# A change to a kernel

A Trainium2 kernel in raw Bass. Each change is traced through the code before it is run; then its result is given, and at the end why.

## The inputs

From the reference program:

~~~python
kernel_name = 'mk_adaln_d1_jaxref_r4_8c4e5a'
~~~

The reference program's inputs, by name, type and shape:

~~~text
L0_attn_x: float32 [8, 1024, 256]
L0_attn_Wq_w: float32 [256, 256]
L0_attn_Wq_b: float32 [256]
L0_attn_Wk_w: float32 [256, 256]
L0_attn_Wk_b: float32 [256]
L0_attn_Wv_w: float32 [256, 256]
L0_attn_Wv_b: float32 [256]
L0_attn_Wo_w: float32 [256, 256]
L0_attn_Wo_b: float32 [256]
L0_ffn_W_fc: float32 [1024, 256]
L0_ffn_W_proj: float32 [256, 1024]
L0_c: float32 [8, 256]
L0_wmod: float32 [256, 1536]
~~~

## The kernel

This version passes the check below. Parts that the changes do not touch are left out, as marked.

~~~python
from contextlib import ExitStack
import concourse.bass as bass
from concourse import mybir
F32 = mybir.dt.float32
BF16 = mybir.dt.bfloat16
ACT = mybir.ActivationFunctionType
ALU = mybir.AluOpType
AX_X = mybir.AxisListType.X
B, S, D, H, DK = 8, 1024, 256, 16, 16
FF = 4 * D
P = 128
NB = S // P
NT = D // P
NF = FF // P
QH = 4
NQ = H // QH
BANK = 512
# ... lines 18 to 23 left out
NPROD = 6
KROWS = NPROD * DK
MROWS = 2 * NB
# ... lines 27 to 41 left out
TRI = 3
# ... lines 43 to 46 left out
LAG_R, LAG_E, LAG_P = 5, 6, 7
LAST = NUNIT + 14
LB = B - 1
TILES = [[(_h, 0, 0, 1), (_h, 2, 0, 3), (_h, 3, 0, 4)] for _h in range(QH)]
TILES.append([(_h, 1, 0, 2) for _h in range(QH)])
FIRST_TILES = len(TILES)
for _h in range(QH):
    TILES += [[(_h, 7, 0, 8)], [(_h, 4, 4, 1), (_h, 6, 0, 7)], [(_h, 5, 0, 6), (_h, 4, 0, 2)]]
TILES.append([(_h, 4, 2, 2) for _h in range(QH)])
SLOT_OF = {5: 0, 4: 6, 6: 11, 7: 18, 0: 26, 2: 27, 3: 30, 1: 34}
# ... lines 57 to 62 stand in the diff
SECOND_AT = {2: 3, 3: 3, 4: 3, 5: 3, 6: 3, 7: 3}
SECOND_TURN = 8
OUT_AT = 7
FRONT = {(2, 3): ('T1', 0), (1, 0): ('T1', 1), (1, 3): ('T1', 2), (5, 0): ('T1', 3), (3, 3): ('QK', 0), (5, 3): ('QK', 1), (6, 0): ('QK', 2), (13, 0): ('QK', 3), (15, 0): ('QK', 4), (16, 3): ('QK', 5), (17, 0): ('QK', 6), (15, 3): ('V', 0), (19, 3): ('QK', 7), (24, 0): ('V', 1), (21, 3): ('V', 2), (29, 0): ('V', 3), (35, 0): ('BH', 0), (35, 3): ('BT', 0)}
# ... lines 67 to 90 left out
    b, at = divmod(n, PERIOD)
# ... lines 92 to 112 left out
        at = sum(sum(table[k]) for k in table if k < q)
# ... lines 114 to 122 left out
CHUNK_END = [ends_of(table_of(r)) for r in range(LB)]
LN2_AT = {13: (0, 1), 14: (2, 3, 4, 5), 15: (6, 7)}
# ... lines 125 to 131 stand in the diff
for _n in range(LAST):
    for _piece in placed(_n):
# ... lines 134 to 140 left out
QK_NO = {p: k for k, p in enumerate(sorted((p for p in PIECE_NO if p[0] == "QK"), key=PIECE_NO.get))}
# ... lines 142 to 147 left out
        at = BEGIN_TILES + sum(BEGIN_AT[k] for k in BEGIN_AT if k < n)
# ... lines 149 to 151 left out
        at = sum(table[k] for k in table if k < s)
# ... lines 153 to 171 left out
for _n in range(LAST):
    if 0 <= _n - LAG_R < NUNIT:
        for _k in range(2):
            RING_NO["r", _n - LAG_R, _k] = len(RING_NO)
    for _g, _k in tiles_of(_n):
# ... lines 177 to 182 stand in the diff
        return 0, range(NB // 2, NB)
    if 0 <= n < NUNIT and g + 1 < NG and s == (TURN_AT if g else SECOND_TURN):
# ... lines 185 to 192 left out
def mixed(n):
    return 0 <= n - LAG_P < NUNIT and (n - LAG_P) % NU == MIXED
def piece_first(n):
# ... lines 196 to 202 stand in the diff
        turn = ("turn", *turn_of(*turns(n))) if turns(n) else None
        begin = [p[0], st[0]] if piece_first(n) else [st[0], p[0]]
        steps.append([*begin, st[1], p[1], *([] if late_turn(n) else [turn]), st[2], p[2], st[3], p[3], *([turn] if late_turn(n) else [])])
    steps.append(TAIL)
    for order in steps:
        for item in order:
# ... lines 209 to 215 left out
    out, at = [], 0
# ... lines 217 to 220 left out
C_ID, C_MQ, C_MT, C_SEL, C_DS, C_U, C_AB, C_8, C_OH = 0, 128, 256, 384, 390, 428, 466, 470, 480
# ... lines 222 to 230 left out
        for part in range(3):
# ... lines 232 to 262 left out
def build(nc, x, wqT, wkT, wvT, woT, bq, bk, bv, bo, wfcT, wprojT, cT, wmod, consts, out):
    gate_dram = nc.dram_tensor("gate_scratch", (B, 2 * D), F32).ap()
    part_dram = [nc.dram_tensor(f"{n}_parts", (2, D, NPROD, S), BF16).ap() for n in "qk"]
    levels = spike_levels()
    with ExitStack() as ctx:
        def sb(name, shape, dt=F32):
            return ctx.enter_context(nc.sbuf_tensor(name, shape, dt))
        def sem(name):
            return ctx.enter_context(nc.semaphore(name))
        e = sb("e", [P, ES, QH, BANK])
        q_st = sb("q_st", [P, 2, QH, S], BF16)
        k_st = sb("k_st", [P, 2, QH, S], BF16)
        m_sb = sb("m_sb", [P, S], BF16)
        v1 = sb("v1", [P, 2, NB, H, VW])
        x_in = sb("x_in", [P, NB, D])
# ... lines 278 to 287 left out
        w_q, w_k, w_v, w_o = (sb(n, [P, NT, D]) for n in ("w_q", "w_k", "w_v", "w_o"))
# ... lines 289 to 296 left out
        negmax = sb("negmax", [P, SLOTS, QH])
        maxp = sb("maxp", [P, SLOTS, 2, QH], BF16)
        b_qk = sb("b_qk", [P, 2, NT])
        b_out = sb("b_out", [P, D], BF16)
        one = sb("one", [P, 1], BF16)
        gates = sb("gates", [P, 2, D])
        modc = sb("modc", [P, 2, 2 * NT, B])
        ln_stats = sb("ln_stats", [P, NB, 6])
        mv1, mv2 = sb("mv1", [P, NB, 2]), sb("mv2", [P, NB, 2])
        rstd1, rstd2 = sb("rstd1", [P, NB]), sb("rstd2", [P, NB])
        ln_a = sb("ln_a", [P, NB])
        ln_b = sb("ln_b", [P, NB])
        eps = sb("eps", [P, 1])
        ab = sb("ab", [P, 4])
        id_f = sb("id_f", [P, P])
        id_b = sb("id_b", [P, P], BF16)
        mask_q = sb("mask_q", [P, P], BF16)
        sel = sb("sel", [P, 2 * TRI], BF16)
        d_ones = sb("d_ones", [P, 31 + 2 * TRI])
        u_ind = sb("u_ind", [P, NB - 2 + 32])
        eight = sb("eight", [P, NB])
        suf_p = o_t[:, 0:BANK].rearrange("p (h c) -> p h c", h=H)
# ... lines 319 to 325 stand in the diff
        b_h = ef[0:32, 7936:7936 + D // 2].bitcast(BF16)
        first_f = ef[:, 8192:8192 + 8 * BANK].rearrange("p (k n) -> p k n", k=8)
        def parts_of(no):
            if 2 <= no < 8:
                home = (tok, x_res, hT2)[no // 2 - 1]
                flat = home[:, :, :].rearrange("p a n -> p (a n)").bitcast(BF16)
                return flat[:, 3 * BANK * (no % 2):3 * BANK * (no % 2 + 1)].rearrange("p (k n) -> p k n", k=3)
            return qk_p[:, no % 2, :, :]
        def whole_of(no):
            return first_f[:, no, :] if no < 8 else qk_f[:, no % 2, :]
        ring = [ctx.enter_context(nc.psum_tensor(f"ring{i}", [P, 2 * BANK], F32)) for i in range(2)]
# ... lines 337 to 347 stand in the diff
            sem(n) for n in ("d_ready", "r_log", "r_exp", "r_newton", "r_hi", "r_rest", "r_mid", "rp_ready"))
        e2_done, pv_done, pv_evac, o_rec = (sem(n) for n in ("e2_done", "pv_done", "pv_evac", "o_rec"))
        max_hi, max_lo, turn_ready, turned = (sem(n) for n in ("max_hi", "max_lo", "turn_ready", "turned"))
        m_in = [sem(f"m_head{hh}_in") for hh in range(QH)]
        first_m_in = [[sem(f"first_m{half}_head{hh}_in") for hh in range(QH)] for half in range(2)]
        stack = [sem("stack0"), sem("stack1")]
        split_mid, split_rest, split_lo = (sem(n) for n in ("split_mid", "split_rest", "split_lo"))
        stored = [sem("stored0"), sem("stored1")]
        bias_step, own_evac = sem("bias_step"), sem("own_evac")
        xin_in, back_ready, cols_ready = (sem(n) for n in ("xin_in", "back_ready", "cols_ready"))
        gate_in = [sem("attention_gate_in"), sem("ffn_gate_in")]
        res_in = [sem(f"res{c}_in") for c in range(4)]
        x2_ready = sem("x2_ready")
        stats1_done, aggr1, log1, exp1_done, newton1 = (
            sem(n) for n in ("stats1_done", "aggr1", "log1", "exp1_done", "newton1"))
        stats2_done, aggr2, log2, exp2_done, newton2 = (
            sem(n) for n in ("stats2_done", "aggr2", "log2", "exp2_done", "newton2"))
        xn1 = [sem("xn1_first"), sem("xn1_second")]
        xn2 = [sem("xn2_first"), sem("xn2_second")]
        squared, lif, fin, out_stored = (sem(n) for n in ("squared", "lif", "fin", "out_stored"))
        zeroed = sem("zeroed")
        first_stack = [sem(f"first_stack{hh}") for hh in range(QH)]
        last_sum, last_step, last_fin, last_stored = (sem(n) for n in ("last_sum", "last_step", "last_fin", "last_stored"))
        back_sum, back_evac = sem("back_sum"), sem("back_evac")
# ... lines 372 to 379 left out
        def last_bank(no):
            return ring[(no // 2 + 1 + RING_NO["o", NG - 1, 1]) % 2][:, BANK * (no % 2):BANK * (no % 2) + D]
        def piece_done(eng, *piece):
            if piece in OWN_NO:
                eng.wait_ge(own_evac, OWN_NO[piece] + 1)
            else:
# ... lines 386 to 391 stand in the diff
            return r == LB - 1 and CHUNK_END[r][c] + 1 >= PERIOD
        def counted(r, c):
# ... lines 394 to 396 left out
        def _(sp):
            x_rows = x.rearrange("b (t p) d -> p b t d", p=P)
            o_rows = out.rearrange("b (t p) d -> p b t d", p=P)
            gate_rows = gate_dram.rearrange("b (a n) -> b a n", a=2)
            def load_x(r):
                sp.dma_start(x_in[:, :, :], x_rows[:, r, :, :]).then_inc(xin_in, 16)
            def store_parts(r, n):
                no = QK_NO["QK", r, n]
                ot, t, half = n // 4, n // 2 % 2, n % 2
                sp.wait_ge(split_lo, no + 1)
                for at, copies, part, of in (QP, KP)[t]:
                    src = parts_of(no)[:, part:part + of, :]
                    if of < copies:
                        src = src.to_broadcast([P, copies, BANK])
                    sp.dma_start(part_dram[t][r % 2, P * ot:P * ot + P, at:at + copies, BANK * half:BANK * half + BANK],
                                 src).then_inc(stored[no % 2], 16)
            def load_stacks(g):
# ... lines 414 to 421 stand in the diff
                                 dram[b % 2, f0:f0 + QH * DK, :, :].rearrange("(h d) a n -> (d a) h n", h=QH)).then_inc(stack[g % 2], 16)
            def load_maxima(g, blocks):
                sp.wait_ge(turned, turn_no(g, blocks) + 1)
                own = slice(P * blocks[0], P * blocks[-1] + P)
# ... lines 426 to 458 stand in the diff
                if n < NUNIT and n % NU == 0 and n // NU + 1 < NG:
                    load_stacks(n // NU + 1)
                if n == 10:
                    sp.dma_start(w_fc[:, :, :], wfcT.rearrange("(k p) n -> p k n", p=P)).then_inc(ffn_in, 16)
                    sp.dma_start(w_proj[:, :, :], wprojT.rearrange("(f p) n -> p f n", p=P)).then_inc(ffn_in, 16)
                if n < NUNIT and s == 26 and b + 2 < B:
# ... lines 465 to 471 left out
                for r, q in backs(n):
                    if q == 4 and r < LB or q == 20 - PERIOD and r == LB:
                        if r:
                            piece_done(sp, "O", r - 1, 3)
                        else:
                            sp.wait_ge(gates_stored, 16)
# ... lines 478 to 510 left out
        def _(pe):
# ... lines 512 to 525 left out
            def turn(ps, src, n):
                half, ft = n // NT, n % NT
# ... lines 528 to 538 left out
            def piece(item):
# ... lines 540 to 544 left out
                elif kind == "QK":
                    ot, t, half = n // 4, n // 2 % 2, n % 2
# ... lines 547 to 553 left out
                elif kind == "BH":
                    piece_done(pe, "V", r, 3)
                    for j in range(1, NB):
                        own = slice(32 * (j % 4), 32 * (j % 4) + 32)
# ... lines 558 to 585 left out
            def quantum(n, r, c, i, f):
                if n % TRI == 0 or n > NUNIT:
                    pe.wait_ge(r_newton, 2 * (min(n, NUNIT) // TRI - 1) + 1)
# ... lines 589 to 592 left out
                mm = pe.matmul(sums[:, HALF:HALF + D], gT[:, f, P * i:P * i + P], w_proj[:, f, :],
                               start=(n > NUNIT and f == 0), stop=(f == NF - 1), skip_group_check=True)
                if f == NF - 1:
                    mm.then_inc(back_sum, 1)
            def maxima(g, k):
# ... lines 598 to 603 stand in the diff
                for hh, i, first, count in TILES[k]:
                    q = q_st[0:KROWS, g % 2, hh, P * i:P * i + P]
                    c, end, shift, diag = off, off + P * count, P * first - off, off + P * (i - first)
                    while c < end:
                        stop = min(end, (c // BANK + 1) * BANK)
                        own = c <= diag < stop
                        mm = pe.matmul(slot[:, c:stop], q, k_st[0:KROWS, g % 2, hh, c + shift:stop + shift],
                                       start=True, stop=not own, skip_group_check=True)
                        if own:
                            mm = pe.matmul(slot[:, diag:diag + P], id_b[:, :], mask_q[:, :], start=False, stop=True, skip_group_check=True)
                        c = stop
                    off = end
                mm.then_inc(ring_ready, 1)
            def turn_maxima(g, blocks):
                view = score_bank("turn", *turn_of(g, blocks)).bitcast(BF16)
                pe.wait_ge(max_lo, turn_no(g, blocks) + 1)
                for i in blocks:
                    at = SLOT_OF[i]
                    mm = pe.transpose(view[0:QH * MROWS, P * i:P * i + P], maxp[:, at:at + NB, :, :].rearrange("p w a h -> p (w a h)"), id_b[:, :])
                mm.then_inc(turn_ready, 1)
# ... lines 624 to 668 left out
            def mixed_products(m):
                pe.wait_ge(pv_evac, 2 * (m // NU) + 1)
                strip, c = columns(MIXED)[1]
                strip_products(m, strip, c, True).then_inc(mixed_done, 1)
            def one_over_sums(m, pair):
                slot = ring_slot("r", m, pair)
                pe.wait_ge(rp_ready, m // TRI + 1)
                for c in range(2):
                    row = 2 * (m % TRI) + c
                    for i in range(2):
                        own = slice(32 * (2 * pair + i), 32 * (2 * pair + i) + 32)
# ... lines 680 to 682 left out
            def outputs(g, blocks):
                half = int(blocks[0] > 0)
                slot = ring_slot("o", g, half)
                pe.wait_ge(pv_evac, 2 * g + (2 if blocks[-1] == NB - 1 else 1))
                for i in blocks:
                    mm = pe.transpose(slot[:, P * i:P * i + P], o_t[:, P * i:P * i + P], id_f[:, :])
                mm.then_inc(ring_ready, 1)
            def columns_of(m):
# ... lines 691 to 726 stand in the diff
                tiles = tiles_of(n)
                places = {0: (), 1: (3,), 2: (0, 1), 3: (0, 1, 3), 4: (0, 1, 2, 3)}[len(tiles)]
# ... lines 729 to 734 stand in the diff
                    sum_unit(n - 1)
                if 0 <= n - LAG_R < NUNIT:
                    one_over_sums(n - LAG_R, 0)
                    one_over_sums(n - LAG_R, 1)
                if piece_first(n) and p[0]:
                    piece(p[0])
# ... lines 741 to 744 left out
                for hh in range(QH):
# ... lines 746 to 754 left out
                    if tile in at:
                        maxima(*at[tile])
                    if hh == 3 and turned_out(n):
                        outputs(*turned_out(n))
                    for item in single[hh]:
# ... lines 760 to 766 stand in the diff
                pe.wait_ge(squared, 16 * LB + 4 * c + 4)
                pe.wait_ge(ring_free, len(RING_NO) - (1 if c == 0 else 0))
# ... lines 769 to 788 left out
        def _(act):
            def rstd_guess(r, aggr, logged, exped, mv, ln_a, rstd, own=slice(0, NB)):
                act.wait_ge(aggr, r + 1)
                act.activation(ln_a[:, own], mv[:, own, 1], ACT.Ln, bias=eps[:, 0:1]).then_inc(logged, 1)
                act.wait_ge(logged, r + 1)
                act.activation(rstd[:, own], ln_a[:, own], ACT.Exp, scale=-0.5).then_inc(exped, 1)
# ... lines 795 to 797 left out
            def take(item):
                kind, r, n = item
                if item in OWN_NO:
                    return
                ps = score[SCORE_SLOT[item][0]][:, :]
                piece_full(act, *item)
                if kind == "T1":
                    modulate(ps, hT1, r, 0, n // NT, n % NT)
                elif kind == "QK":
                    no = QK_NO[item]
                    ot, t = n // 4, n // 2 % 2
                    if no >= 8:
                        act.wait_ge(split_lo, no - 1)
                        act.wait_ge(stored[no % 2], 48 * (no // 2))
                    act.activation(whole_of(no), ps, ACT.Identity, bias=b_qk[:, t, ot:ot + 1])
                    act.activation(parts_of(no)[:, 0, :], ps, ACT.Identity, bias=b_qk[:, t, ot:ot + 1]).then_inc(piece_evac, 1)
                elif kind == "V":
                    if r >= 2:
                        act.wait_ge(pv_done, blocks(PERIOD * (r - 1) + LAG_P - 1))
                    act.copy(v1[:, r % 2, 2 * n:2 * n + 2, :, 0:DK], ps.rearrange("p (i h d) -> p i h d", i=2, d=DK)).then_inc(piece_evac, 1)
                elif kind == "BH":
                    out_no = last_turned(PIECE_STEP[item])
                    if out_no is not None:
                        act.wait_ge(ring_ready, RING_NO["o", out_no, 0] + 1)
                    act.copy(suf_p[:, :, 0:VW], ps[:, 0:H * VW].rearrange("p (h c) -> p h c", h=H)).then_inc(piece_evac, 1)
                elif kind == "BT":
                    if r >= 2:
                        act.wait_ge(pv_evac, 2 * NQ * (r - 1))
                    act.copy(suf[:, r % 2, :, :], ps[:, 0:NQ * NB].rearrange("p (g i) -> p g i", g=NQ)).then_inc(piece_evac, 1)
                elif kind == "AT":
                    act.copy((last_h if r == LB else hT2)[:, n % NT, BANK * (n // NT):BANK * (n // NT) + BANK], ps).then_inc(piece_evac, 1)
                elif kind == "T2":
                    modulate(ps, last_h if r == LB else hT2, r, 1, n // NT, n % NT)
                elif kind == "F1":
                    pair = n % 4
                    if r == LB:
                        if n == 0:
                            act.wait_ge(mixed_done, NG)
                        act.wait_ge(pv_done, blocks(NUNIT + n // 4))
                    g = last_g[n // 4] if r == LB else gT
                    act.activation(g[:, 2 * pair:2 * pair + 2, :], ps.rearrange("p (f n) -> p f n", f=2), ACT.Relu).then_inc(piece_evac, 1)
# ... lines 839 to 843 left out
            def take_turned(g, blocks):
# ... lines 845 to 851 left out
                own = slice(P * blocks[0], P * blocks[-1] + P)
                act.copy(m_sb[0:QH * MROWS, own],
                         score[SCORE_SLOT[("turn", *turn_of(g, blocks))][0]][:, :].bitcast(BF16)[0:QH * MROWS, own]).then_inc(turned, 1)
            def first_exp(n, hh):
                if hh == 0 and n >= ES:
                    act.wait_ge(pv_done, blocks(n))
                if hh == 0 and mixed(n):
                    act.wait_ge(mixed_done, (n - LAG_P) // NU + 1)
                act.wait_ge(st_ready, QH * n + hh + 1)
                act.activation(e[:, n % ES, hh, :], score[SCORE_SLOT["st", n, hh][0]][:, :], ACT.Exp, scale=DK ** -0.5).then_inc(e1_done, 1)
# ... lines 862 to 865 left out
            def sum_log(t):
# ... lines 867 to 869 left out
                act.activation(r_a[:, :], sums[:, 0:HALF], ACT.Ln).then_inc(r_log, 1)
            def sum_exp(t):
# ... lines 872 to 893 stand in the diff
                t = n // TRI - 1
                inverse = n % TRI == 0 and 0 <= t < NUNIT // TRI
# ... lines 896 to 899 left out
                if inverse:
# ... lines 901 to 906 stand in the diff
                    if p[hh] and not (hh == 0 and piece_first(n)):
                        take(p[hh])
# ... lines 909 to 911 left out
                        take_sum(*item)
# ... lines 913 to 921 stand in the diff
                if s == max(LN2_AT) + 1 and 0 < b < B:
                    rstd_guess(b - 1, aggr2, log2, exp2_done, mv2, ln_a, rstd2)
# ... lines 924 to 928 left out
        def _(dve):
            def stats(src, to, i):
                return dve.bn_stats(to[:, i, :], src[:, i, :])
            def aggregate(r, done, to, mv, ln_b, aggr, tiles=range(NB)):
                dve.wait_ge(done, r + 1)
                dve.memset(ln_b[:, :], 0.0)
                for i in tiles:
                    ins = dve.bn_aggr(mv[:, i, :], to[:, i, :])
                ins.then_inc(aggr, 1)
            def newton(r, aggr, exped, own, mv, ln_b, rstd, at=slice(0, NB)):
                dve.wait_ge(aggr, r + 1)
                dve.wait_ge(exped, r + 1)
                dve.scalar_tensor_tensor(out=ln_b[:, at], in0=mv[:, at, 1], scalar=EPS, in1=rstd[:, at],
                                         op0=ALU.add, op1=ALU.mult).then_inc(own, 1)
                dve.wait_ge(own, 4 * r + 1)
                dve.tensor_tensor(ln_b[:, at], ln_b[:, at], rstd[:, at], ALU.mult).then_inc(own, 1)
                dve.wait_ge(own, 4 * r + 2)
                dve.tensor_scalar(ln_b[:, at], ln_b[:, at], -0.5, 1.5, ALU.mult, ALU.add).then_inc(own, 1)
                dve.wait_ge(own, 4 * r + 3)
                dve.tensor_tensor(rstd[:, at], ln_b[:, at], rstd[:, at], ALU.mult).then_inc(own, 1)
            def maxima(g, k):
                slot = ring[RING_NO["m", g, k] % 2]
                dve.wait_ge(ring_ready, RING_NO["m", g, k] + 1)
                hh, i, first, count = TILES[k][0]
                at, heads = SLOT_OF[i] + first, len({t[0] for t in TILES[k]})
                dve.tensor_reduce(negmax[:, at:at + NB // heads, hh:hh + heads].rearrange("p w h -> p h w"), slot[:, :].rearrange("p (h a n) -> p h a n", h=heads, n=P), AX_X,
                                  ALU.max, negate=True).then_inc(ring_free, 1)
                if g == 0 and k == FIRST_TILES - 1:
                    split_maxima(g, k, range(NB // 2))
                elif k == len(TILES) - 1:
                    split_maxima(g, k, range(0 if g else NB // 2, NB))
            def split_maxima(g, k, blocks):
                no = turn_no(g, blocks)
                own = slice(*HALF_SLOTS[blocks[0] // 4]) if g == 0 else slice(0, SLOTS)
# ... lines 963 to 1028 left out
            def last_stats(half):
                for i in range(4 * half, 4 * half + 4):
                    dve.wait_ge(x2_ready, 4 * LB + i // 2 + 1)
                    ins = dve.bn_stats(ln_stats[:, i, :], last_res(i))
# ... lines 1033 to 1044 left out
            def last_spikes(no):
# ... lines 1046 to 1050 left out
                for k in range(1, STEPS):
                    dve.wait_ge(last_step, STEPS * no + k)
                    dve.scalar_tensor_tensor(out=a, in0=ps, scalar=levels[k], in1=a, op0=ALU.is_gt, op1=ALU.add).then_inc(last_step, 1)
                dve.wait_ge(last_step, STEPS * no + STEPS)
                dve.tensor_tensor(a, a, gates[:, 1, :], ALU.mult).then_inc(last_fin, 1)
                dve.wait_ge(last_fin, 2 * no + 1)
                dve.tensor_tensor(a, a, last_res(no), ALU.add).then_inc(last_fin, 1)
            def normalise(r, tiles, src, mv, rstd, own, done):
                dve.wait_ge(own, 4 * r + 4)
                for i in tiles:
                    dve.tensor_scalar(x_in[:, i, :], src[:, i, :], mv[:, i, 0:1], rstd[:, i:i + 1], ALU.subtract, ALU.mult).then_inc(done, 1)
            def split_first(n):
                no = QK_NO["QK", 0, n]
                f, p3 = whole_of(no), parts_of(no)
                piece_done(dve, "QK", 0, n)
                dve.tensor_tensor(p3[:, 1, :], f, p3[:, 0, :], ALU.subtract).then_inc(split_mid, 1)
                dve.wait_ge(split_mid, no + 1)
# ... lines 1068 to 1112 stand in the diff
            dve.wait_ge(mod_own, 5)
# ... lines 1114 to 1145 stand in the diff
                if 0 <= n - LAG_P < NUNIT and (n - LAG_P) % NU in (MIXED, NU - 1):
                    take_products((n - LAG_P) // NU, int((n - LAG_P) % NU == NU - 1), n)
# ... lines 1148 to 1168 left out
                if 0 < b < B:
                    r = b - 1
                    if s in LN2_AT:
                        for i in LN2_AT[s]:
                            dve.wait_ge(x2_ready, 4 * r + i // 2 + 1)
                            ins = stats(x_res, ln_stats, i)
# ... lines 1175 to 1208 left out
        def _(pool):
            def normalise(r, tiles, src, mv, rstd, own, done):
                pool.wait_ge(own, 4 * r + 4)
                for i in tiles:
                    pool.tensor_scalar(x_in[:, i, :], src[:, i, :], mv[:, i, 0:1], rstd[:, i:i + 1], ALU.subtract, ALU.mult).then_inc(done, 1)
# ... lines 1214 to 1233 left out
            def count_spikes(r, c, k):
# ... lines 1235 to 1239 left out
                else:
# ... lines 1241 to 1244 left out
                    pool.tensor_tensor(acc[:, :], acc[:, :], below[:, :], ALU.add).then_inc(lif, 1)
            def split_inverses(t):
                part = r_p[:, t % 2, :]
                if t >= 2:
                    pool.wait_ge(ring_ready, RING_NO["r", TRI * (t - 1) - 1, 1] + 1)
                pool.wait_ge(r_newton, 2 * t + 2)
                pool.tensor_scalar(part, r_b[:, :], ab[:, 0:1], None, ALU.mult).then_inc(r_hi, 1)
                pool.wait_ge(r_hi, t + 1)
                pool.tensor_tensor(r_a[:, :], r_b[:, :], part, ALU.add).then_inc(r_rest, 1)
                pool.wait_ge(r_rest, t + 1)
                pool.tensor_scalar(part, r_a[:, :], ab[:, 1:2], None, ALU.mult).then_inc(r_mid, 1)
                pool.wait_ge(r_mid, t + 1)
# ... lines 1257 to 1271 stand in the diff
                if n % TRI == 0 and 0 <= t < NUNIT // TRI:
                    split_inverses(t)
# ... lines 1274 to 1276 left out
                for r, q in backs(n):
                    if r == LB:
                        continue
                    if q == CHUNK_END[r][0] - 4:
                        pool.wait_ge(gate_in[1], 16 * (r + 1))
                        pool.tensor_scalar(gates[:, 1, :], gates[:, 1, :], 0.2, None, ALU.mult).then_inc(back_ready, 1)
                    if q == max(LN2_AT) + 2:
                        normalise(r, range(4, NB), x_res, mv2, rstd2, newton2, xn2[1])
                    for c in range(4):
# ... lines 1286 to 1288 left out
                        if q == CHUNK_END[r][c] + 3:
# ... lines 1290 to 1292 left out
                            pool.tensor_tensor(a, a, gates[:, 1:2, :].to_broadcast([P, 2, D]), ALU.mult).then_inc(fin, 1)
                            pool.wait_ge(fin, 8 * r + 2 * c + 1)
# ... lines 1295 to 1301 stand in the diff
            pool.tensor_scalar(gates[:, 1, :], gates[:, 1, :], 0.2, None, ALU.mult).then_inc(back_ready, 1)
def kernel(**inputs):
# ... lines 1304 to 1323 left out
~~~

## The check

Each version is built for the chip and then run in the instruction-level simulator with its race detector on. The run must end, and the outputs must be finite and agree with the reference within bounds. A version can fail by a data race, a semaphore race, a deadlock, NaN or inf, wrong values, a read of memory that it has not written, or a refusal by the build. The simulator fills memory that was never written with NaN and refuses most reads of bytes that still belong to an earlier tile.

## Change 1, to the kernel above

~~~diff
--- before.py
+++ after.py
@@ -57,6 +57,7 @@
 HALF_SLOTS = [(26, 42), (0, 26)]
 SLOTS = 42
 TILES_AT = {1: 3, 2: 3, 3: 3, 4: 3, 5: 3, 6: 3}
+PAIRED = ()
 TURN_AT = 7
 BEGIN_TILES = 10
 BEGIN_AT = {0: 4, 1: 4}
@@ -125,7 +126,8 @@
 BACK_ENDED = [0]
 for _n in range(LAST):
     BACK_ENDED.append(BACK_ENDED[-1] + sum(len(sums_ended(_n, _k)) for _k in range(4)))
-PROLOGUE = [("T1", 0, n) for n in range(4)] + [("QK", 0, n) for n in range(8)] + [("V", 0, n) for n in range(2)]
+PROLOGUE = [("T1", 0, 0), ("T1", 0, 1), ("QK", 0, 0), ("QK", 0, 2), ("T1", 0, 2), ("T1", 0, 3), ("QK", 0, 1), ("QK", 0, 3)]
+PROLOGUE += [("QK", 0, n) for n in range(4, 8)] + [("V", 0, n) for n in range(2)]
 PIECE_NO = {}
 for _piece in PROLOGUE:
     PIECE_NO[_piece] = len(PIECE_NO)
@@ -177,6 +179,8 @@
         RING_NO["m", _g, _k] = len(RING_NO)
     if turned_out(_n):
         RING_NO["o", turned_out(_n)[0], int(turned_out(_n)[1][0] > 0)] = len(RING_NO)
+def first_no(r, half=0):
+    return r + 1 if r else half
 def turns(n):
     g, s = divmod(n, NU)
     if late_turn(n):
@@ -196,7 +200,7 @@
     return mixed(n) or n == max(BEGIN_AT) + 1
 def score_slots():
     out, held, at = {}, [None, None], 0
-    steps = [[*PROLOGUE[:12], ("turn", 0, 0), *PROLOGUE[12:]]]
+    steps = [[*PROLOGUE[:13], ("turn", 0, 0), *PROLOGUE[13:]]]
     for n in range(LAST):
         p = placed(n)
         st = [("st", n, hh) for hh in range(QH)] if n < NUNIT else [None] * QH
@@ -319,7 +323,7 @@
         ef = e[:, :, :, :].rearrange("p s h n -> p (s h n)")
         c_sb = ef[:, 0:C_END]
         c_T, c_e, c_s = (ef[:, 2048 + 64 * n:2048 + 64 * n + NT * B] for n in range(3))
-        gate_sb, gate_t, gate_u = (ef[0:B, 2560 + 2 * D * n:2560 + 2 * D * (n + 1)] for n in range(3))
+        gate_sb, gate_t, gate_u = (ef[0:B, 6 * QH * BANK + 2 * D * n:6 * QH * BANK + 2 * D * (n + 1)] for n in range(3))
         wmod_sb = ef[:, 4096:4096 + NT * 6 * D].rearrange("p (k n) -> p k n", k=NT)
         b_v = ef[:, 7200:7200 + NT]
         b_o, b_a = (ef[0:32, 7424 + D * n:7424 + D * (n + 1)] for n in range(2))
@@ -337,11 +341,12 @@
         score = [ctx.enter_context(nc.psum_tensor(f"score{i}", [P, BANK], F32)) for i in range(2)]
         sums = ctx.enter_context(nc.psum_tensor("sums", [P, BANK], F32))
         pv = ctx.enter_context(nc.psum_tensor("pv", [P, BANK], F32))
-        consts_in, weights_in, ffn_in = sem("consts_in"), sem("weights_in"), sem("ffn_in")
+        consts_in, qk_weights_in, weights_in, ffn_in = sem("consts_in"), sem("qk_weights_in"), sem("weights_in"), sem("ffn_in")
         mod_exp, mod_own, silu, mod_product, gates_made, gates_stored, ready, onehot = (
             sem(n) for n in ("mod_exp", "mod_own", "silu", "mod_product", "gates_made", "gates_stored", "ready", "onehot"))
-        mod_in, onehot_in = sem("mod_in"), sem("onehot_in")
-        mixed_done = sem("mixed_done")
+        c_in, mod_in, onehot_in = sem("c_in"), [sem("mod_first_in"), sem("mod_rest_in")], sem("onehot_in")
+        pv_cleared = sem("pv_cleared")
+        mixed_done, onehot_copied = sem("mixed_done"), sem("onehot_copied")
         st_ready, e1_done, piece_ready, piece_evac = (sem(n) for n in ("st_ready", "e1_done", "piece_ready", "piece_evac"))
         ring_ready, ring_free = sem("ring_ready"), sem("ring_free")
         d_ready, r_log, r_exp, r_newton, r_hi, r_rest, r_mid, rp_ready = (
@@ -386,6 +391,8 @@
                 eng.wait_ge(piece_evac, EVAC_NO[piece] + 1)
         def piece_full(eng, *piece):
             eng.wait_ge(piece_ready, PIECE_NO[piece] + 1)
+        def columns_bank(m):
+            return ring[0][:, 0:2 * NT * B] if m == 0 else pv[:, D:D + 2 * NT * B]
         def blocks(n):
             return n - LAG_P + 1
         def by_vector(r, c):
@@ -414,8 +421,7 @@
                 b, f0 = g // NQ, QH * DK * (g % NQ)
                 if g >= 2:
                     sp.wait_ge(st_ready, QH * NU * (g - 1))
-                for par in range(2):
-                    no = QK_NO["QK", b, 4 * (g % NQ // 2) + 2 + par]
+                for no in sorted(QK_NO["QK", b, 4 * (g % NQ // 2) + k] for k in range(4))[2:]:
                     sp.wait_ge(stored[no % 2], 48 * (no // 2 + 1))
                 for stacked, dram in ((q_st, part_dram[0]), (k_st, part_dram[1])):
                     sp.dma_start(stacked[0:KROWS, g % 2, :, :],
@@ -426,33 +432,47 @@
                 for hh in range(QH):
                     landed = m_in[hh] if g else first_m_in[blocks[0] // 4][hh]
                     sp.dma_start(q_st[KROWS:KROWS + MROWS, g % 2, hh, own], m_sb[hh:QH * MROWS:QH, own]).then_inc(landed, 16)
-            load_x(0)
-            sp.dma_start(c_T, cT).then_inc(mod_in, 16)
+            half = NB // 2
+            wmod_rows = wmod.rearrange("(k p) n -> p k n", p=P)
+            sp.dma_start(x_in[:, 0:half, :], x_rows[:, 0, 0:half, :]).then_inc(xin_in, 16)
+            sp.dma_start(c_T, cT).then_inc(c_in, 16)
+            sp.dma_start(wmod_sb[:, :, 0:2 * D], wmod_rows[:, :, 0:2 * D]).then_inc(mod_in[0], 16)
             sp.dma_start(c_sb[:, 0:C_OH], consts[:, 0:C_OH]).then_inc(consts_in, 16)
-            sp.dma_start(wmod_sb, wmod.rearrange("(k p) n -> p k n", p=P)).then_inc(mod_in, 16)
+            for t, w in ((w_q, wqT), (w_k, wkT)):
+                sp.dma_start(t[:, :, :], w.rearrange("(k p) n -> p k n", p=P)).then_inc(qk_weights_in, 16)
+            for n, v in enumerate((bq, bk)):
+                sp.dma_start(b_qk[:, n, :], v).then_inc(qk_weights_in, 16)
+            sp.dma_start(x_in[:, half:NB, :], x_rows[:, 0, half:NB, :]).then_inc(xin_in, 16)
             own = slice(KROWS, KROWS + MROWS)
             sp.dma_start(c_sb[own, C_OH:C_END], consts[own, C_OH:C_END]).then_inc(onehot_in, 16)
-            for t, w in ((w_q, wqT), (w_k, wkT), (w_v, wvT), (w_o, woT)):
+            sp.dma_start(wmod_sb[:, :, 2 * D:6 * D], wmod_rows[:, :, 2 * D:6 * D]).then_inc(mod_in[1], 16)
+            for t, w in ((w_v, wvT), (w_o, woT)):
                 sp.dma_start(t[:, :, :], w.rearrange("(k p) n -> p k n", p=P)).then_inc(weights_in, 16)
-            for n, v in enumerate((bq, bk)):
-                sp.dma_start(b_qk[:, n, :], v).then_inc(weights_in, 16)
             sp.dma_start(b_v, bv.rearrange("(n p) -> p n", p=P), allow_slow_non_contiguous=True).then_inc(weights_in, 16)
             sp.dma_start(b_o, bo.rearrange("(a n) -> a n", a=1).to_broadcast([32, D])).then_inc(weights_in, 16)
-            for n in range(4):
+            def first_stacks(part):
+                for par in range(2):
+                    sp.wait_ge(stored[par], 48 * (part + 1))
+                cols = slice(BANK * part, BANK * part + BANK)
+                for hh in range(QH):
+                    for stacked, dram in ((q_st, part_dram[0]), (k_st, part_dram[1])):
+                        sp.dma_start(stacked[0:KROWS, 0, hh, cols],
+                                     dram[0, DK * hh:DK * hh + DK, :, cols].rearrange("d a n -> (d a) n")).then_inc(first_stack[hh], 16)
+            for n in (0, 2):
                 store_parts(0, n)
-            for par in range(2):
-                sp.wait_ge(stored[par], 96)
-            for hh in range(QH):
-                for stacked, dram in ((q_st, part_dram[0]), (k_st, part_dram[1])):
-                    sp.dma_start(stacked[0:KROWS, 0, hh, :],
-                                 dram[0, DK * hh:DK * hh + DK, :, :].rearrange("d a n -> (d a) n")).then_inc(first_stack[hh], 16)
+            sp.wait_ge(onehot, 1)
+            one_hot = k_st[own, 0, 0, :].unsqueeze(1)
+            sp.dma_start(k_st[own, 0, 1:QH, :], one_hot.to_broadcast([MROWS, QH - 1, S])).then_inc(onehot_copied, 16)
+            sp.dma_start(k_st[own, 1, :, :], one_hot.to_broadcast([MROWS, QH, S])).then_inc(onehot_copied, 16)
+            first_stacks(0)
+            for n in (1, 3):
+                store_parts(0, n)
+            first_stacks(1)
+            load_maxima(0, range(NB // 2))
             sp.wait_ge(gates_made, 1)
             sp.dma_start(gate_dram, gate_sb).then_inc(gates_stored, 16)
-            for n in (4, 5):
-                store_parts(0, n)
-            load_maxima(0, range(NB // 2))
             load_x(1)
-            for n in (6, 7):
+            for n in (4, 5, 6, 7):
                 store_parts(0, n)
             def step(n):
                 b, s = divmod(n, PERIOD)
@@ -598,6 +618,8 @@
                 slot = ring_slot("m", g, k)
                 if g == 0 and k < QH:
                     pe.wait_ge(first_stack[k], 32)
+                elif g == 0 and k in range(FIRST_TILES, FIRST_TILES + 3 * QH, 3):
+                    pe.wait_ge(first_stack[(k - FIRST_TILES) // 3], 64)
                 elif g and k == 0:
                     pe.wait_ge(stack[g % 2], 32 * ((g + 1) // 2))
                 off = 0
@@ -691,36 +713,41 @@
                 for n in range(2 * NT):
                     at, col = B * n, 3 * D * m + P * n
                     for k in range(NT):
-                        mm = pe.matmul(ring[m][:, at:at + B], wmod_sb[:, k, col:col + P], c_s[:, B * k:B * k + B], start=(k == 0), stop=(k == NT - 1))
+                        mm = pe.matmul(columns_bank(m)[:, at:at + B], wmod_sb[:, k, col:col + P], c_s[:, B * k:B * k + B],
+                                       start=(k == 0), stop=(k == NT - 1), skip_group_check=True)
                 mm.then_inc(mod_product, 1)
-            pe.wait_ge(mod_in, 32)
+            pe.wait_ge(mod_in[0], 16)
             pe.wait_ge(silu, 1)
             columns_of(0)
             pe.wait_ge(ready, 1)
-            for item in PROLOGUE[:4]:
+            for item in PROLOGUE[:2]:
                 piece(item)
-            pe.wait_ge(weights_in, 128)
-            for item in PROLOGUE[4:8]:
+            pe.wait_ge(qk_weights_in, 64)
+            for item in PROLOGUE[2:8]:
                 piece(item)
+            pe.wait_ge(weights_in, 64)
             for k in range(NT):
-                mm = pe.matmul(pv[0:32, 0:D], b_v[:, k:k + 1].to_broadcast([P, 32]), w_o[:, k, :], start=(k == 0), stop=(k == NT - 1))
+                mm = pe.matmul(pv[0:32, 0:D], b_v[:, k:k + 1].to_broadcast([P, 32]), w_o[:, k, :], start=(k == 0), stop=(k == NT - 1), skip_group_check=True)
             mm.then_inc(mod_product, 1)
+            pe.wait_ge(mod_in[1], 16)
             for m in range(2):
                 col = 3 * D * m + 2 * D
                 for k in range(NT):
-                    mm = pe.matmul(ring[1][0:B, BANK + D * m:BANK + D * m + D], c_s[:, B * k:B * k + B], wmod_sb[:, k, col:col + D], start=(k == 0), stop=(k == NT - 1))
+                    mm = pe.matmul(sums[0:B, D * m:D * m + D], c_s[:, B * k:B * k + B], wmod_sb[:, k, col:col + D], start=(k == 0), stop=(k == NT - 1), skip_group_check=True)
             mm.then_inc(mod_product, 1)
+            for item in PROLOGUE[8:10]:
+                piece(item)
             columns_of(1)
-            for item in PROLOGUE[8:12]:
+            for item in PROLOGUE[10:12]:
                 piece(item)
-            pe.wait_ge(cols_ready, 2)
-            for k in range(BEGIN_TILES):
+            for k in range(FIRST_TILES):
                 maxima(0, k)
-                if k == FIRST_TILES:
-                    turn_maxima(0, range(NB // 2))
-                if k in (FIRST_TILES + 2, FIRST_TILES + 4):
-                    piece(PROLOGUE[12 + (k - FIRST_TILES - 2) // 2])
-            pe.wait_ge(onehot, 1)
+            piece(PROLOGUE[12])
+            turn_maxima(0, range(NB // 2))
+            piece(PROLOGUE[13])
+            for k in range(FIRST_TILES, BEGIN_TILES):
+                maxima(0, k)
+            pe.wait_ge(onehot_copied, 32)
             def step(n):
                 p = placed(n)
                 single = quanta(n)
@@ -729,6 +756,8 @@
                 if n == max(BEGIN_AT) + 1:
                     places = (-1, 1, 3)
                 at = {place: tile for place, tile in zip(places, tiles)}
+                if n == LAG_P:
+                    pe.wait_ge(pv_cleared, 1)
                 if 0 <= n - LAG_P < NUNIT:
                     products(n - LAG_P)
                 if 0 <= n - 1 < NUNIT:
@@ -760,7 +789,7 @@
                         quantum(n, *item)
                 if late_turn(n):
                     turn_maxima(*turns(n))
-            pe.wait_ge(bias_step, 6)
+            pe.wait_ge(gates_made, 1)
             for n in range(LAST):
                 step(n)
             def last_sums(c):
@@ -872,22 +901,26 @@
                 act.wait_ge(r_log, t + 1)
                 act.activation(r_a[:, :], r_a[:, :], ACT.Exp, scale=-1.0).then_inc(r_exp, 1)
             act.preload_act_table_set("natural_log_exp_and_others")
-            act.wait_ge(mod_in, 32)
+            act.wait_ge(c_in, 16)
             act.activation(c_e, c_T, ACT.Exp, scale=-1.0).then_inc(mod_exp, 1)
             act.wait_ge(ready, 1)
-            rstd_guess(0, aggr1, log1, exp1_done, mv1, ln_a, rstd1)
+            rstd_guess(first_no(0), aggr1, log1, exp1_done, mv1, ln_a, rstd1, slice(0, NB // 2))
+            act.copy(mask_q[:, :], c_sb[:, C_MQ:C_MQ + P])
+            act.copy(sel[:, :], c_sb[:, C_SEL:C_SEL + 2 * TRI])
+            act.copy(d_ones[:, :], c_sb[:, C_DS:C_DS + 31 + 2 * TRI])
+            act.copy(u_ind[:, :], c_sb[:, C_U:C_U + NB - 2 + 32])
+            act.copy(eight[:, :], c_sb[:, C_8:C_8 + NB])
+            act.copy(ab[:, :], c_sb[:, C_AB:C_AB + 4])
             act.wait_ge(cols_ready, 1)
-            for item in PROLOGUE[:4]:
+            for item in PROLOGUE[:2]:
                 take(item)
-            act.wait_ge(weights_in, 128)
-            for item in PROLOGUE[4:12]:
+            rstd_guess(first_no(0, 1), aggr1, log1, exp1_done, mv1, ln_a, rstd1, slice(NB // 2, NB))
+            act.wait_ge(qk_weights_in, 64)
+            for item in PROLOGUE[2:13]:
                 take(item)
             act.wait_ge(zeroed, 1)
             take_turned(0, range(NB // 2))
-            for item in PROLOGUE[12:]:
-                take(item)
-            act.wait_ge(gates_stored, 16)
-            act.wait_ge(cols_ready, 2)
+            take(PROLOGUE[13])
             def step(n):
                 b, s = divmod(n, PERIOD)
                 p = placed(n)
@@ -901,6 +934,12 @@
                     sum_exp(t)
                 if piece_first(n) and p[0]:
                     take(p[0])
+                if n == 1:
+                    act.wait_ge(cols_ready, 2)
+                if n == 3:
+                    act.wait_ge(bias_step, 5)
+                if n == 6:
+                    act.wait_ge(gates_stored, 16)
                 for hh in range(QH):
                     if n < NUNIT:
                         first_exp(n, hh)
@@ -913,9 +952,9 @@
                 if late_turn(n):
                     take_turned(*turns(n))
                 if s == 34 and b + 2 < B:
-                    rstd_guess(b + 2, aggr1, log1, exp1_done, mv1, ln_a, rstd1)
+                    rstd_guess(first_no(b + 2), aggr1, log1, exp1_done, mv1, ln_a, rstd1)
                 if n == 6:
-                    rstd_guess(1, aggr1, log1, exp1_done, mv1, ln_a, rstd1)
+                    rstd_guess(first_no(1), aggr1, log1, exp1_done, mv1, ln_a, rstd1)
                 for half in range(2):
                     if n == NUNIT + LATE_NORM[half][0]:
                         rstd_guess(LB + half, aggr2, log2, exp2_done, mv2, ln_a, rstd2, slice(4 * half, 4 * half + 4))
@@ -1068,45 +1107,47 @@
                 dve.tensor_tensor(f, f, p3[:, 0, :], ALU.subtract).then_inc(split_rest, 1)
                 dve.wait_ge(split_rest, no + 1)
                 dve.tensor_tensor(p3[:, 2, :], f, p3[:, 1, :], ALU.subtract).then_inc(split_lo, 1)
+            def take_columns(m):
+                dve.wait_ge(mod_product, (1, 4)[m])
+                cols = columns_bank(m)[:, :].rearrange("p (n b) -> p n b", b=B)
+                dve.tensor_copy(modc[:, m, 0:NT, :], cols[:, 0:NT, :])
+                dve.tensor_scalar(modc[:, m, NT:2 * NT, :], cols[:, NT:2 * NT, :], 1.0, None, ALU.add).then_inc(cols_ready, 1)
+            def first_half_norm(half):
+                own = range(half * NB // 2, (half + 1) * NB // 2)
+                dve.wait_ge(xin_in, 16 * (half + 1))
+                for i in own:
+                    ins = stats(x_in, ln_stats, i)
+                ins.then_inc(stats1_done, 1)
+                aggregate(first_no(0, half), stats1_done, ln_stats, mv1, ln_b, aggr1, own)
             dve.memset(eps[:, :], EPS)
             dve.memset(v1[:, :, :, :, DK:VW], 1.0)
-            dve.wait_ge(xin_in, 16)
-            for i in range(NB):
-                ins = stats(x_in, ln_stats, i)
-            ins.then_inc(stats1_done, 1)
-            aggregate(0, stats1_done, ln_stats, mv1, ln_b, aggr1)
-            dve.wait_ge(consts_in, 16)
-            dve.tensor_copy(id_f[:, :], c_sb[:, C_ID:C_ID + P])
-            dve.tensor_copy(id_b[:, :], c_sb[:, C_ID:C_ID + P]).then_inc(ready, 1)
+            dve.memset(negmax[:, :, :], 0.0)
+            dve.memset(one[:, :], 1.0)
+            dve.memset(b_out[:, :], 0.0)
+            dve.memset(m_sb[:, :], 0.0).then_inc(zeroed, 1)
             dve.wait_ge(mod_exp, 1)
             dve.tensor_scalar(c_e, c_e, 1.0, None, ALU.add).then_inc(mod_own, 1)
             dve.wait_ge(mod_own, 1)
             dve.reciprocal(c_s, c_e).then_inc(mod_own, 1)
             dve.wait_ge(mod_own, 2)
             dve.tensor_tensor(c_s, c_s, c_T, ALU.mult).then_inc(silu, 1)
-            newton(0, aggr1, exp1_done, newton1, mv1, ln_b, rstd1)
-            normalise(0, range(4), x_in, mv1, rstd1, newton1, xn1[0])
-            normalise(0, range(4, NB), x_in, mv1, rstd1, newton1, xn1[1])
-            def take_columns(m):
-                dve.wait_ge(mod_product, (1, 4)[m])
-                cols = ring[m][:, 0:2 * NT * B].rearrange("p (n b) -> p n b", b=B)
-                dve.tensor_copy(modc[:, m, 0:NT, :], cols[:, 0:NT, :])
-                dve.tensor_scalar(modc[:, m, NT:2 * NT, :], cols[:, NT:2 * NT, :], 1.0, None, ALU.add).then_inc(cols_ready, 1)
+            first_half_norm(0)
+            dve.wait_ge(consts_in, 16)
+            dve.tensor_copy(id_f[:, :], c_sb[:, C_ID:C_ID + P])
+            dve.tensor_copy(id_b[:, :], c_sb[:, C_ID:C_ID + P]).then_inc(ready, 1)
+            lower, upper = slice(0, NB // 2), slice(NB // 2, NB)
+            newton(first_no(0), aggr1, exp1_done, newton1, mv1, ln_b, rstd1, lower)
+            normalise(first_no(0), range(4), x_in, mv1, rstd1, newton1, xn1[0])
             take_columns(0)
-            dve.tensor_copy(mask_q[:, :], c_sb[:, C_MQ:C_MQ + P])
-            dve.tensor_copy(sel[:, :], c_sb[:, C_SEL:C_SEL + 2 * TRI])
-            dve.tensor_copy(d_ones[:, :], c_sb[:, C_DS:C_DS + 31 + 2 * TRI])
-            dve.tensor_copy(u_ind[:, :], c_sb[:, C_U:C_U + NB - 2 + 32])
-            dve.tensor_copy(eight[:, :], c_sb[:, C_8:C_8 + NB])
-            dve.tensor_copy(ab[:, :], c_sb[:, C_AB:C_AB + 4])
-            dve.memset(negmax[:, :, :], 0.0)
-            dve.memset(m_sb[:, :], 0.0).then_inc(zeroed, 1)
-            dve.memset(one[:, :], 1.0)
-            dve.memset(b_out[:, :], 0.0)
-            for n in range(4):
+            first_half_norm(1)
+            newton(first_no(0, 1), aggr1, exp1_done, newton1, mv1, ln_b, rstd1, upper)
+            normalise(first_no(0, 1), range(4, NB), x_in, mv1, rstd1, newton1, xn1[1])
+            for n in (0, 2, 1, 3):
                 split_first(n)
+            for k in range(FIRST_TILES):
+                maxima(0, k)
             dve.wait_ge(mod_product, 3)
-            dve.tensor_copy(gate_sb, ring[1][0:B, BANK:BANK + 2 * D]).then_inc(mod_own, 1)
+            dve.tensor_copy(gate_sb, sums[0:B, 0:2 * D]).then_inc(mod_own, 1)
             dve.wait_ge(mod_own, 3)
             dve.tensor_scalar(gate_t, gate_sb, 0.0, 2.0, ALU.is_ge, ALU.mult).then_inc(mod_own, 1)
             dve.scalar_tensor_tensor(out=gate_u, in0=gate_sb, scalar=-1.0, in1=gate_sb, op0=ALU.mult, op1=ALU.max).then_inc(mod_own, 1)
@@ -1114,32 +1155,27 @@
             dve.tensor_scalar(gate_u, gate_u, 0.25, None, ALU.max).then_inc(mod_own, 1)
             dve.wait_ge(mod_own, 6)
             dve.scalar_tensor_tensor(out=gate_sb, in0=gate_t, scalar=-1.0, in1=gate_u, op0=ALU.add, op1=ALU.mult).then_inc(gates_made, 1)
+            dve.wait_ge(weights_in, 64)
             dve.tensor_tensor(b_o, pv[0:32, 0:D], b_o, ALU.add).then_inc(bias_step, 1)
             take_columns(1)
             dve.wait_ge(bias_step, 1)
-            dve.tensor_scalar(b_h, b_o, ab[0:32, 2:3], None, ALU.mult).then_inc(bias_step, 1)
-            dve.wait_ge(bias_step, 2)
-            dve.tensor_tensor(b_a, b_o, b_h, ALU.add).then_inc(bias_step, 1)
-            dve.wait_ge(bias_step, 3)
-            dve.tensor_scalar(b_h, b_a, ab[0:32, 3:4], None, ALU.mult).then_inc(bias_step, 1)
-            dve.wait_ge(bias_step, 4)
-            dve.tensor_tensor(b_out[0:3, :], b_a[0:3, :], b_h[0:3, :], ALU.add).then_inc(bias_step, 1)
-            dve.memset(pv[:, :], 0.0).then_inc(bias_step, 1)
-            for k in range(BEGIN_TILES):
+            dve.wait_ge(cols_ready, 2)
+            dve.memset(pv[:, :], 0.0).then_inc(pv_cleared, 1)
+            for k in range(FIRST_TILES, BEGIN_TILES):
                 maxima(0, k)
             def first_norm(n, r, k):
                 if k in range(4):
                     if k == 0:
-                        dve.wait_ge(xin_in, 16 * (r + 1))
+                        dve.wait_ge(xin_in, 16 * (r + 2))
                     stats(x_in, ln_stats, 2 * k)
                     ins = stats(x_in, ln_stats, 2 * k + 1)
                     if k == 3:
                         ins.then_inc(stats1_done, 1)
                 elif k == 4:
-                    aggregate(r, stats1_done, ln_stats, mv1, ln_b, aggr1)
+                    aggregate(first_no(r), stats1_done, ln_stats, mv1, ln_b, aggr1)
                 elif k == 5:
-                    newton(r, aggr1, exp1_done, newton1, mv1, ln_b, rstd1)
-                    normalise(r, range(4), x_in, mv1, rstd1, newton1, xn1[0])
+                    newton(first_no(r), aggr1, exp1_done, newton1, mv1, ln_b, rstd1)
+                    normalise(first_no(r), range(4), x_in, mv1, rstd1, newton1, xn1[0])
             def step(n):
                 b, s = divmod(n, PERIOD)
                 t = n // TRI - 1
@@ -1257,15 +1293,20 @@
                 pool.tensor_tensor(part, r_a[:, :], part, ALU.add).then_inc(rp_ready, 1)
             pool.wait_ge(onehot_in, 16)
             pool.wait_ge(xn1[1], 4)
-            for par in range(2):
-                for hh in range(QH):
-                    ins = pool.tensor_copy(k_st[KROWS:KROWS + MROWS, par, hh, :], c_sb[KROWS:KROWS + MROWS, C_OH:C_OH + S])
-            ins.then_inc(onehot, 1)
+            pool.tensor_copy(k_st[KROWS:KROWS + MROWS, 0, 0, :], c_sb[KROWS:KROWS + MROWS, C_OH:C_OH + S]).then_inc(onehot, 1)
             pool.wait_ge(onehot, 1)
-            pool.wait_ge(weights_in, 128)
             pool.wait_ge(split_lo, 4)
             for item in PROLOGUE[8:12]:
                 finish(item)
+            pool.wait_ge(zeroed, 1)
+            pool.wait_ge(bias_step, 1)
+            pool.tensor_scalar(b_h, b_o, ab[0:32, 2:3], None, ALU.mult).then_inc(bias_step, 1)
+            pool.wait_ge(bias_step, 2)
+            pool.tensor_tensor(b_a, b_o, b_h, ALU.add).then_inc(bias_step, 1)
+            pool.wait_ge(bias_step, 3)
+            pool.tensor_scalar(b_h, b_a, ab[0:32, 3:4], None, ALU.mult).then_inc(bias_step, 1)
+            pool.wait_ge(bias_step, 4)
+            pool.tensor_tensor(b_out[0:3, :], b_a[0:3, :], b_h[0:3, :], ALU.add).then_inc(bias_step, 1)
             def step(n):
                 b, s = divmod(n, PERIOD)
                 t = n // TRI - 1
@@ -1295,7 +1336,7 @@
                             pool.tensor_tensor(a, a, x_res[:, 2 * c:2 * c + 2, :], ALU.add).then_inc(fin, 1)
                 for r, k in ([(b + 2, s - 35)] if b + 2 < B else []) + ([(1, n - 7)] if b == 0 else []):
                     if k == 0:
-                        normalise(r, range(4, NB), x_in, mv1, rstd1, newton1, xn1[1])
+                        normalise(first_no(r), range(4, NB), x_in, mv1, rstd1, newton1, xn1[1])
             for n in range(LAST):
                 step(n)
             pool.wait_ge(gate_in[1], 16 * B)
~~~

### Trace

1. Hunks in order.
 - `PAIRED = ()`: a new, unused name.
 - `PROLOGUE`: reordered to T1 0,1, QK 0,2, T1 2,3, QK 1,3, then QK 4-7 and V 0,1. `first_no` is added, and the turn moves to index 13 in `score_slots`.
 - `gate_sb/gate_t/gate_u` move to `ef` offset 12288.
 - Semaphores: `qk_weights_in`, `c_in`, a two-entry `mod_in`, `pv_cleared`, `onehot_copied`. `columns_bank` puts m=1 into `pv`.
 - SP: x for item 0 is loaded in two halves on `xin_in`. Weights and wmod are split. Stacks are loaded in two column halves on `first_stack[hh]`, and one-hot rows are copied by DMA.
 - PE: waits of 32 and 64 on `first_stack`, gates into `sums`, a new order, and `pv_cleared`.
 - ACT: constant copies, two half norms, waits at n=1, 3 and 6.
 - DVE: two half norms, maxima moved earlier, bias split removed. Pool takes the bias split and copies a single one-hot block.

2. QK numbering. `QK_NO` sorts by `PIECE_NO`, so QK 0,2,1,3 become no 0,1,2,3. SP stores n=0,2 (no 0,1), and `first_stacks(0)` waits `stored[par] >= 48`. One store of 48 per parity has been issued by then, so this is exact. `first_stacks(1)` waits 96 after no 2,3 and is exact too. `split_first` runs in order 0,2,1,3, so `split_lo` counts match.

3. Other DMA totals. `qk_weights_in`: w_q, w_k, bq, bk give 64, awaited at 64. `weights_in`: w_v, w_o, b_v, b_o give 64, awaited at 64. `mod_in[0]` and `mod_in[1]` take 16 each. `onehot_copied` takes two DMAs, awaited at 32. All are whole totals.

4. `xin_in`. SP issues `sp.dma_start(x_in[:, 0:half, :], ...).then_inc(xin_in, 16)`. After c_T, wmod, consts and four weight DMAs it issues `sp.dma_start(x_in[:, half:NB, :], ...).then_inc(xin_in, 16)`. No `sp.wait_ge` stands between them. DVE then runs `dve.wait_ge(xin_in, 16 * (half + 1))`, which for half 0 is `>= 16`.
 Question: can 16 be reached before the first half has landed? Both transfers can be in flight, and each raises the same semaphore in parts. For example, 15 increments of the first plus 1 of the second make 16. The Trainium skill's DMA page says exactly this: completion is not FIFO per issuing engine, and two DMAs in flight on one semaphore can let a wait pass early; it advises one semaphore per in-flight slot.
 Does something later order them? The second DMA waits for nothing DVE does. The first `bn_stats` follows the wait directly and reads `x_in[:, 0..3, :]`. So nothing found here keeps the wait from being met by different increments. In the version before, one `load_x(0)` raised `xin_in` to 16, so the wait was exact.

5. `first_stack[hh]`. `first_stacks(0)` issues q and k for columns 0-511, 32 per head. SP then stores n=1,3, waits `stored >= 96`, and issues another 32 on the same semaphore. PE for k=0 waits `first_stack[0] >= 32`.
 Does SP wait for the first 32 before adding the second? It waits for `split_lo` 3,4 and `stored`, which come from PROLOGUE items 2-7, ahead of any PE maxima. Neither depends on `first_stack`. So part 1's increments can help reach 32 while part 0's q or k is unfinished, the same fault as in step 4. The wait of 64 is a total and is exact.

6. `pv` shared by the bias row and `columns_of(1)`. Could PE write `pv[:, D:...]` while DVE reads `pv[0:32, 0:D]`? DVE reads it after `maxima(0, k)` for the first tiles, each waiting `ring_ready`. PE issues those tiles after `columns_of(1)`, and the Trainium skill states that matmuls complete in program order. The read is ordered behind the write. `memset(pv)` follows `cols_ready >= 2`, and PE waits `pv_cleared` at n = LAG_P.

7. Gates in `sums`. DVE reads them after `mod_product >= 3`. PE waits `gates_made` before its steps, so `sums` is not overwritten early.

8. Removal of PE's `cols_ready, 2`. Does `maxima(0, 0)` overwrite `ring[0]` while DVE reads columns from it? ACT takes T1 only after `cols_ready >= 1`, QK follows that T1, and the stacks follow QK. The chain closes. `columns_of(1)` no longer lies in the ring.

9. Scratch in `e`. Unit 0 overwrites c_sb: ACT's own constant copies precede it and are covered by ACT's later wait on `log1` in the second `rstd_guess`, and PE waits `onehot_copied` before stepping. Unit 1 overwrites c_s and waits `cols_ready 2`. Unit 3 overwrites b_o and waits `bias_step 5`. Unit 6 begins at 6*2048 = 12288, where the gates now lie, and waits `gates_stored`. wmod ends at 7168 in unit 3's slot, and its reads are over by `cols_ready 2`.

10. Norm counters. `first_no` gives 0, 1 for the halves, then r+1. `newton` for item 1 uses 4*2+4 = 12 on `newton1`, which is right. First-norm waits become `16 * (r + 2)`: 48 for r=1, matching three DMAs. `load_x(1)` follows `load_maxima`, well after both halves were consumed.

11. Pool bias split. `bias_step` goes 1 (DVE) to 5 (Pool), each step waited. `ab` comes from ACT before the QK evacuations that lead to `split_lo 4`. All operands are in SBUF, legal for Pool. Deadlock: SP waits `onehot`, which needs `xn1[1]`, which needs `cols_ready 1` and ACT's second guess. None of these needs a stack, so there is no cycle.

12. Ranking. The `xin_in` wait of 16 is met first, in the first DVE norm, with two unordered DMAs on that semaphore. It is a structural fault on every schedule where the second DMA can be issued before the wait, and nothing prevents that. The `first_stack` wait of 32 repeats it later. The remaining places close. The forecast is a semaphore race on `xin_in`.

Verdict before the run: it fails with a semaphore race (chance of passing: 13 in 100).

### Result

The version passed the check.

## Why change 1 passed

A near version failed with a data race:

~~~text
RaceCondition: Serialization hazard (Pool instruction with Q7 core 0 reading SBUF partitions 96-111 then Pool instruction with Q7 core 6 reading SBUF partitions 96-111): the earlier instruction is Pool instruction #5 and engine Pool is only synchronized with Pool instructions through #4 when the current instruction issues; two Q7 cores both reading, or both writing, the same 16 SBUF partitions at the same time can corrupt data and hang the Pool engine (seen on trn2 hardware). Make the Pool engine wait for the earlier instruction's completion before it issues the current one.
Earlier instruction:
[cut]
~~~

From that version to this one:

~~~diff
--- before.py
+++ after.py
@@ -1160,4 +1160,5 @@
             take_columns(1)
             dve.wait_ge(bias_step, 1)
+            dve.wait_ge(cols_ready, 2)
             dve.memset(pv[:, :], 0.0).then_inc(pv_cleared, 1)
             for k in range(FIRST_TILES, BEGIN_TILES):
@@ -1294,4 +1295,5 @@
             pool.wait_ge(xn1[1], 4)
             pool.tensor_copy(k_st[KROWS:KROWS + MROWS, 0, 0, :], c_sb[KROWS:KROWS + MROWS, C_OH:C_OH + S]).then_inc(onehot, 1)
+            pool.wait_ge(onehot, 1)
             pool.wait_ge(split_lo, 4)
             for item in PROLOGUE[8:12]:
~~~

The change cuts the Pool one-hot copy to `pool.tensor_copy(k_st[KROWS:KROWS + MROWS, 0, 0, :], ...)` and follows it with `finish(item)`. The copy covers 16 partitions from `KROWS` = 96. Q7 cores are counted from an operand's start, so core 0 reads partitions 96-111. In an instruction starting at partition 0, core 6 reads them.

The message states the deciding rule: two Q7 cores must not both read, or both write, the same 16 SBUF partitions at once. The Trainium skill's GPSIMD page adds that consecutive Pool instructions are no barrier between cores.

`pool.wait_ge(onehot, 1)` makes Pool wait for the copy to complete. The near version lacked it and failed on exactly core 0, then core 6, at 96-111. The earlier instruction is this copy, whose operands start at 96 and which alone raises `onehot`; the later one is likely a full-width instruction of the first `finish`, whose body is not printed. `split_lo` cannot replace the wait: DVE's `split_first` raises it, and that does not depend on the copy. The other added line, `dve.wait_ge(cols_ready, 2)`, stands on DVE before `dve.memset(pv[:, :], 0.0)` and does not make Pool wait for the copy. The kernel before the change had the same wait, after its eight copies.

The two DMAs on `xin_in` did not trip the check. That settles nothing about the chip.

The trace in hindsight. Step 4 turned a chip warning into a forecast of the checker's verdict. It read `dve.wait_ge(xin_in, 16 * (half + 1))` beside two DMAs with no wait between them, and did not look at what DVE had waited for before it. DVE waits `mod_exp` before that wait, ACT raises `mod_exp` after `c_in`, and SP issues c_T's DMA behind the first half, so by the DMA page c_T's full count probably covers the first half as well, and step 12's "on every schedule" was unsupported. Step 5 did the same with `first_stack`. It also passed over what `stored` orders: the stores of n=1,3 are issued on SP after part 0, and by the DMA page each engine's increment lands only after that engine's earlier writes, so the wait for 96 before part 1 probably covers part 0 as well. Both patterns are in the passing version. The DMA page does warn that a wait can pass early when two DMAs in flight share a semaphore. That page reports the effect as seen on trn2 in one test program; no chip run of this kernel is shown.

No step visited the place that mattered. Step 11 checked Pool's counts and legality and met `onehot` only as SP's wait. It did not compare the copy's start at `KROWS` with the following Pool work, where the context line `pool.wait_ge(onehot, 1)` closes the overlap.

To carry over. When a Pool instruction starting at a nonzero partition is next to one starting elsewhere, map both to Q7 cores from their own starts and find the completion wait between them. Before a skill page's warning about two DMAs sharing a semaphore becomes a forecast of what this check reports, look for what already orders the first DMA ahead of the wait, such as a later DMA issued on the same engine, and running on at least the SDMA engines that the first one uses, whose full count the waiting engine's earlier waits already cover.
